# Key-part ring in the additive attention: who fills it, how many blocks per copy, and its semaphore counts

A Trainium2 kernel in raw Bass, reviewed for correctness before it was run.

## The reference

~~~python
import numpy as np
import jax
import jax.numpy as jnp
def _softmax(x, axis=-1):
    return jax.nn.softmax(x, axis=axis)
def _gelu(x):
    return jax.nn.gelu(x, approximate=True)
def _silu(x):
    return jax.nn.silu(x)
def _sigmoid(x):
    return jax.nn.sigmoid(x)
def _layernorm(x, axis=-1, eps=1e-5):
    m = jnp.mean(x, axis=axis, keepdims=True)
    v = jnp.var(x, axis=axis, keepdims=True)
    return (x - m) / jnp.sqrt(v + eps)
def _scatter_add(tgt, idx, src, axis=0):
    return tgt.at[idx].add(src)
def _segment_sum(src, seg, n):
    return jax.ops.segment_sum(src, seg, n)
kernel_name = 'mk_conv_attn_hybrid_d2_conv_nchw128_ebcd05'
def setup_inputs(seed: int = 0):
    np.random.seed(seed)
    _w = jnp.asarray
    def _rec_inputs():
        import jax
        import jax.numpy as jnp
        _gk = jax.random.key(seed)
        x = -0.0005207 + 1.001 * jax.random.normal(jax.random.fold_in(_gk, 1), (4, 128, 64, 64), jnp.float32)
        return x
    x = _rec_inputs()
    def _L0_conv_setup():
        import jax, jax.numpy as jnp
        import numpy as np
        def _prelu(x, a):
            return jnp.where(x >= 0, x, a * x)
        def _conv1x1(x, w, b, a):
            y = jnp.einsum('oc,nchw->nohw', w, x) + b[None, :, None, None]
            return _prelu(y, a)
        key = jax.random.key(seed)
        ks = jax.random.split(key, 8)
        N, C, H, W = (4, 128, 64, 64)
        Cr = C // 2
        sC = 1.0 / np.sqrt(C)
        x = jax.random.normal(ks[0], (N, C, H, W), dtype=jnp.float32)
        w1 = jax.random.normal(ks[1], (Cr, C), dtype=jnp.float32) * sC
        b1 = jnp.zeros((Cr,), dtype=jnp.float32)
        a1 = jnp.asarray(0.25, dtype=jnp.float32)
        w2 = jax.random.normal(ks[2], (Cr, C), dtype=jnp.float32) * sC
        b2 = jnp.zeros((Cr,), dtype=jnp.float32)
        a2 = jnp.asarray(0.25, dtype=jnp.float32)
        wa = jax.random.normal(ks[3], (C, C), dtype=jnp.float32) * sC
        ba = jnp.zeros((C,), dtype=jnp.float32)
        aa = jnp.asarray(0.25, dtype=jnp.float32)
        return {'x': x, 'w1': w1, 'b1': b1, 'a1': a1, 'w2': w2, 'b2': b2, 'a2': a2, 'wa': wa, 'ba': ba, 'aa': aa}
    _L0_conv_all = _L0_conv_setup()
    _L0_conv_in = {k: v for k, v in _L0_conv_all.items() if k in ('w1', 'b1', 'a1', 'w2', 'b2', 'a2', 'wa', 'ba', 'aa', )}
    del _L0_conv_all
    def _L1_attn_setup():
        import jax, jax.numpy as jnp
        import numpy as np
        B, S, H, A = (8, 1024, 128, 16)
        key = jax.random.key(seed)
        ks = jax.random.split(key, 5)
        scale = 1.0 / np.sqrt(2 * H)
        return {'x': jax.random.normal(ks[0], (B, S, H), dtype=jnp.float32), 'W1': jax.random.normal(ks[1], (2 * H, A), dtype=jnp.float32) * scale, 'b1': jax.random.normal(ks[2], (A,), dtype=jnp.float32) * scale, 'w2': jax.random.normal(ks[3], (A, 1), dtype=jnp.float32) * (1.0 / np.sqrt(A)), 'b2': jax.random.normal(ks[4], (1,), dtype=jnp.float32) * (1.0 / np.sqrt(A))}
    _L1_attn_all = _L1_attn_setup()
    _L1_attn_in = {k: v for k, v in _L1_attn_all.items() if k in ('W1', 'b1', 'w2', 'b2', )}
    del _L1_attn_all
    def _L1_ffn_setup():
        import jax, jax.numpy as jnp
        import numpy as np
        B, S, D, E, H, O, K = (512, 2048, 128, 64, 512, 128, 8)
        key = jax.random.key(seed)
        k0, k1, k2, k3 = jax.random.split(key, 4)
        x = jax.random.normal(k0, (B, S, D), dtype=jnp.float32)
        gate_w = jax.random.normal(k1, (E, D), dtype=jnp.float32) * (1.0 / np.sqrt(D))
        gate_b = jnp.zeros((E,), dtype=jnp.float32)
        weight1 = jax.random.uniform(k2, (E, D + 1, H), dtype=jnp.float32, minval=-1.0, maxval=1.0) * (1.0 / np.sqrt(D + 1))
        weight2 = jax.random.uniform(k3, (E, H + 1, O), dtype=jnp.float32, minval=-1.0, maxval=1.0) * (1.0 / np.sqrt(H + 1))
        return {'x': x, 'gate_w': gate_w, 'gate_b': gate_b, 'weight1': weight1, 'weight2': weight2}
    _L1_ffn_all = _L1_ffn_setup()
    _L1_ffn_in = {k: v for k, v in _L1_ffn_all.items() if k in ('gate_w', 'gate_b', 'weight1', 'weight2', )}
    del _L1_ffn_all
    return {
        "x": x,
        "L0_conv_w1": _L0_conv_in["w1"],
        "L0_conv_b1": _L0_conv_in["b1"],
        "L0_conv_a1": _L0_conv_in["a1"],
        "L0_conv_w2": _L0_conv_in["w2"],
        "L0_conv_b2": _L0_conv_in["b2"],
        "L0_conv_a2": _L0_conv_in["a2"],
        "L0_conv_wa": _L0_conv_in["wa"],
        "L0_conv_ba": _L0_conv_in["ba"],
        "L0_conv_aa": _L0_conv_in["aa"],
        "L1_attn_W1": _L1_attn_in["W1"],
        "L1_attn_b1": _L1_attn_in["b1"],
        "L1_attn_w2": _L1_attn_in["w2"],
        "L1_attn_b2": _L1_attn_in["b2"],
        "L1_ffn_gate_w": _L1_ffn_in["gate_w"],
        "L1_ffn_gate_b": _L1_ffn_in["gate_b"],
        "L1_ffn_weight1": _L1_ffn_in["weight1"],
        "L1_ffn_weight2": _L1_ffn_in["weight2"],
    }
def reference(x, L0_conv_w1, L0_conv_b1, L0_conv_a1, L0_conv_w2, L0_conv_b2, L0_conv_a2, L0_conv_wa, L0_conv_ba, L0_conv_aa, L1_attn_W1, L1_attn_b1, L1_attn_w2, L1_attn_b2, L1_ffn_gate_w, L1_ffn_gate_b, L1_ffn_weight1, L1_ffn_weight2):
    import jax
    import jax.numpy as jnp
    def _L0_conv_ref(x, w1, b1, a1, w2, b2, a2, wa, ba, aa):
        import jax, jax.numpy as jnp
        import numpy as np
        def _prelu(x, a):
            return jnp.where(x >= 0, x, a * x)
        def _conv1x1(x, w, b, a):
            y = jnp.einsum('oc,nchw->nohw', w, x) + b[None, :, None, None]
            return _prelu(y, a)
        N, C, H, W = x.shape
        HW = H * W
        e1 = _conv1x1(x, w1, b1, a1).reshape(N, -1, HW)
        e2 = _conv1x1(x, w2, b2, a2).reshape(N, -1, HW)
        asm = _conv1x1(x, wa, ba, aa).reshape(N, C, HW)
        score = jnp.einsum('nci,ncj->nij', e1, e2)
        score = jax.nn.softmax(score, axis=2)
        out = jnp.einsum('nij,ncj->nci', score, asm)
        return out.reshape(N, C, H, W)
    def _L1_attn_ref(x, W1, b1, w2, b2):
        import jax, jax.numpy as jnp
        import numpy as np
        B, S, H, A = (8, 1024, 128, 16)
        h = x.shape[-1]
        f = jnp.einsum('bih,ha->bia', x, W1[:h])
        g = jnp.einsum('bjh,ha->bja', x, W1[h:])
        t = jnp.tanh(f[:, :, None, :] + g[:, None, :, :] + b1)
        scores = jnp.einsum('bija,a->bij', t, w2[:, 0]) + b2[0]
        n_seq = x.shape[1]
        flag = jnp.tril(jnp.ones((n_seq, n_seq), dtype=x.dtype), -1)[None, :, :]
        e = jnp.exp(scores) * flag
        denom = jnp.sum(e, axis=-1, keepdims=True) + 1e-10
        w = e / denom
        return jnp.einsum('bij,bjh->bih', w, x)
    def _L1_ffn_ref(x, gate_w, gate_b, weight1, weight2):
        import jax, jax.numpy as jnp
        import numpy as np
        B, S, D, E, H, O, K = (512, 2048, 128, 64, 512, 128, 8)
        Bn, Sn, Dn = x.shape
        logits = jnp.einsum('bsd,ed->bse', x, gate_w) + gate_b
        probs = jax.nn.softmax(logits, axis=1)
        vals, idx = jax.lax.top_k(probs.transpose(0, 2, 1), K)
        topv = vals.transpose(0, 2, 1)
        topi = idx.transpose(0, 2, 1)
        flat_idx = topi.reshape(Bn, K * E)
        gathered = jnp.take_along_axis(x, flat_idx[:, :, None], axis=1)
        gathered = gathered.reshape(Bn, K, E, Dn)
        pooled = jnp.einsum('bked,bke->bed', gathered, topv)
        ones = jnp.ones((E, Bn, 1), dtype=x.dtype)
        h = jnp.concatenate([pooled.transpose(1, 0, 2), ones], axis=-1)
        h = jax.nn.gelu(jnp.einsum('ebd,edh->ebh', h, weight1), approximate=False)
        h = jnp.concatenate([h, ones], axis=-1)
        out = jnp.einsum('ebh,eho->ebo', h, weight2)
        out = out.transpose(1, 0, 2)
        weighted = jnp.einsum('beo,bke->bkeo', out, topv).reshape(Bn, K * E, O)
        outputs = jnp.zeros((Bn, Sn, O), dtype=x.dtype)
        outputs = outputs.at[jnp.arange(Bn)[:, None], flat_idx].add(weighted)
        return outputs
    def _gn(v, G=32, eps=1e-5):
        B_, C_, H_, W_ = v.shape
        g = v.reshape(B_, G, C_ // G, H_, W_)
        m = jnp.mean(g, axis=(2, 3, 4), keepdims=True)
        s = jnp.var(g, axis=(2, 3, 4), keepdims=True)
        return ((g - m) / jnp.sqrt(s + eps)).reshape(v.shape)
    def _ln_c(v, eps=1e-6):
        m = jnp.mean(v, axis=1, keepdims=True)
        s = jnp.var(v, axis=1, keepdims=True)
        return (v - m) / jnp.sqrt(s + eps)
    def _ln_t(v, eps=1e-5):
        m = jnp.mean(v, axis=-1, keepdims=True)
        s = jnp.var(v, axis=-1, keepdims=True)
        return (v - m) / jnp.sqrt(s + eps)
    def _to_tokens(v):
        B_, C_, H_, W_ = v.shape
        return v.reshape(B_, C_, H_ * W_).transpose(0, 2, 1)
    def _from_tokens(t, like):
        B_, C_, H_, W_ = like.shape
        return t.transpose(0, 2, 1).reshape(B_, C_, H_, W_)
    x = x + _L0_conv_ref(_gn(x), L0_conv_w1, L0_conv_b1, L0_conv_a1, L0_conv_w2, L0_conv_b2, L0_conv_a2, L0_conv_wa, L0_conv_ba, L0_conv_aa)
    t = _to_tokens(x)
    t = t + _L1_attn_ref(_ln_t(t), L1_attn_W1, L1_attn_b1, L1_attn_w2, L1_attn_b2)
    t = t + _L1_ffn_ref(_ln_t(t), L1_ffn_gate_w, L1_ffn_gate_b, L1_ffn_weight1, L1_ffn_weight2)
    x = _from_tokens(t, x)
    return x
_drawn_inputs = setup_inputs
def setup_inputs(seed=0):
    import zlib
    import numpy as np
    out = dict(_drawn_inputs(seed))
    spreads = {'L0_conv_b1': (0.0, 0.1),
     'L0_conv_b2': (0.0, 0.1),
     'L0_conv_ba': (0.0, 0.1),
     'L1_ffn_gate_b': (0.0, 0.1)}
    factors = {'L1_attn_b1': 8.0, 'L1_ffn_gate_w': 8.0, 'L1_ffn_weight1': 8.0, 'L1_ffn_weight2': 8.0}
    for name, (base, spread) in spreads.items():
        noise = np.random.default_rng([zlib.crc32(name.encode()), seed]).standard_normal(out[name].shape)
        drawn = base * np.exp(spread * noise) if base else spread * noise
        out[name] = jnp.asarray(drawn.astype(out[name].dtype))
    for name, factor in factors.items():
        out[name] = (out[name] * factor).astype(out[name].dtype)
    return out
~~~

## The kernel before

This version passed the check below.

Parts that the change does not touch are left out, as marked.

~~~python
import concourse.bass as bass
from concourse import mybir
from contextlib import ExitStack
BATCH, CH, TOK = 4, 128, 4096
HALF = CH // 2
CHUNK = 512
NCH = TOK // CHUNK
BLK = 128
NBLK = TOK // BLK
PER = CHUNK // BLK
AH = 16
KEYS = CH // AH
UNITS = 4
EXP, HID, OUT = 64, 512, 128
GRP = EXP // 4
PAIR = 2
PPC = NBLK // PAIR
PAIRS = NCH * PPC
SKIP = 2
GN_EPS, LN_EPS, DEN_EPS = 1e-5, 1e-5, 1e-10
_COLS = [("ident", 128), ("gmat", 128), ("tri", 128), ("w12", 128), ("wa", 128), ("gw", 64), ("w1a", 128),
         ("w1b", 8 * 128), ("w2k", 4 * 32), ("ba", 128), ("b12", 1), ("a12", 1), ("b1", 1), ("b2", 1),
# ... lines 23 to 27 left out
NPACK = _n
def blocks_before(c):
    return PER * c * (c + 1) // 2
NB = blocks_before(NCH)
class Block:
    def __init__(self, n, c, jb, diag, first, last):
        self.n, self.c, self.jb, self.diag, self.first, self.last = n, c, jb, diag, first, last
        self.off = 0 if diag is None else BLK * diag
        self.par = self.ring = None
def each_block(eng, emit):
    prev = None
    for c in range(NCH):
        n0, full = blocks_before(c), PER * c
        def blk(jb, ring, diag=None):
            x = Block(n0 + jb, c, jb, diag, isinstance(jb, int) and jb == 0, diag == PER - 1)
            x.par, x.ring = ring % 2, ring
            return x
        if full:
# ... lines 46 to 60 left out
def hybrid_kernel(nc, x, pack, sel, w1, w2, b1all, b2all, out, y2_dram, p_dram, eo_dram):
    f32, bf16 = mybir.dt.float32, mybir.dt.bfloat16
    ALU = mybir.AluOpType
    ACT = mybir.ActivationFunctionType
    AXX = mybir.AxisListType.X
    mm = nc.tensor.matmul
    ctx = ExitStack()
    with ctx:
        def sb(name, shape):
            return ctx.enter_context(nc.sbuf_tensor(name, shape, f32))
        def sem(name):
            return ctx.enter_context(nc.semaphore(name))
        PK = sb("packed", [128, NPACK])
        X = sb("residual", [128, TOK])
        XN = sb("normed_channels", [128, TOK])
        E1 = sb("e1_and_minus_max", [HALF + 1, TOK])
        E2 = sb("e2", [HALF, TOK])
        VT = sb("asm_tokens", [128, NBLK, 128])
        XT = sb("normed_tokens", [128, NBLK, 128])
        F = sb("query_part", [128, TOK])
        SA = sb("conv_prob_sums", [128, TOK])
        S = sb("tanh_slots", [128, UNITS, 4, CHUNK])
        PROB = sb("conv_probs", [128, 2, PAIR, CHUNK])
        E2R = sb("e2_and_ones_ring", [HALF + 1, 2, PAIR * BLK])
        VR = sb("asm_ring", [128, 2, PAIR * 128])
        EB = sb("exp_scores", [128, 2, CHUNK])
        DS = sb("exp_sums", [128, 2, CHUNK])
        ACCS = sb("context_copy", [128, CHUNK])
        RD = sb("recip_denominator", [128, CHUNK])
        B = sb("key_part", [128, TOK // KEYS])
        BR = sb("key_part_ring", [128, PER, CH // KEYS])
        XR = sb("value_ring", [128, PER, 128])
        ONES = sb("ones", [128, 128])
        MX = sb("row_max", [128, NBLK, 4])
        M1 = sb("row_max_all", [128, NBLK])
        NM = sb("rows", [NBLK, 128])
        ST = sb("stats", [128, NBLK, 6])
        MV = sb("mean_var", [128, NBLK, 2])
        RS = sb("rstd", [128, NBLK])
        SM = sb("small", [128, 16])
        TOP = sb("top8", [EXP, 8])
        PL = sb("pooled", [128, EXP, BATCH])
        T1 = sb("tmp_low", [128, CHUNK])
        T2 = sb("tmp_high", [128, CHUNK])
        flat = S[:, :, :, :].rearrange("p a b c -> p (a b c)")
        CA = XN[:, :]
        half = XN[:, :].bitcast(bf16)
        E1P, E2H = half[:, 0:TOK], half[:, TOK:2 * TOK]
        E2M = flat[:, 0:TOK // 2].bitcast(bf16)
        XC2 = VT[:, :, :].rearrange("p a b -> p (a b)")
        PT = flat[:, 0:NBLK * EXP].rearrange("p (k e) -> p k e", e=EXP)
        LOG, REM, SELP = E1[0:EXP, :], E2[0:EXP, :], F[0:EXP, :]
        W1G = SA[:, :].rearrange("p (s e h) -> p s e h", s=2, e=4)
        W2G = XN[:, :].rearrange("p (s e c o) -> p s e c o", s=2, e=4, c=4)
        SELB = XC2[0:EXP, 2048:4096]
        B1A = PROB[0:EXP, 0, 0, :]
        B2A = PROB[0:EXP, 0, 1, 0:OUT]
        HS = X[:, 0:HID]
        HT = X[:, 1024:1536].rearrange("p (c m) -> p c m", c=4)
        ES = VT[:, 0:GRP, :]
        EO = XT[0:EXP, 0:BATCH, :]
        YF = [F[:, :], flat[:, 0:TOK]]
        PF = [E1[0:EXP, :], E2[0:EXP, :]]
        PS = ctx.enter_context(nc.psum_tensor("ps", [128, 8, 512], f32))
        ACC, DEN, PVB = PS[:, 4, :], PS[:, 5, :], PS[:, 6, :]
        def pk(k, rows=128):
            a, z = _AT[k]
            return PK[0:rows, a:z]
        w1b = pk("w1b").rearrange("p (r m) -> p r m", r=KEYS)
        w2k = pk("w2k").rearrange("p (k m) -> p k m", k=4)
        s_const = sem("consts_loaded")
        s_ones = sem("ones_set")
        s_x = sem("x_to_norm_loaded")
        s_xr = sem("x_residual_loaded")
        s_y2 = sem("y2_saved")
        s_p = sem("probs_saved")
        s_alone = sem("waits_alone")
        s_v = sem("vector_step")
        s_chst = sem("channel_stats_ready")
        s_chsq = sem("channel_squares_ready")
        s_gv = sem("group_variance_ready")
        s_gd = sem("group_stddev_ready")
        s_lv = sem("token_variance_ready")
        s_ld = sem("token_stddev_ready")
        s_xn = sem("gn_ready")
        s_wr = [sem(f"work_bank_ready{i}") for i in range(2)]
        s_wf = [sem(f"work_bank_free{i}") for i in range(2)]
        s_ea = sem("projections_ready")
        s_eh = sem("e_high_parts_ready")
        s_em = sem("e_middle_parts_ready")
        s_mxq = sem("max_scores_ready")
        s_mxd = sem("max_scores_used")
        s_m1 = sem("row_max_ready")
        s_nm = sem("minus_max_ready")
        s_nmr = sem("minus_max_row_loaded")
        s_cz = sem("conv_sums_cleared")
        s_cr = sem("conv_rings_ready")
        s_qk = sem("conv_scores_ready")
        s_pe = sem("conv_probs_ready")
        s_pv = sem("conv_probs_used")
        s_pt1 = sem("conv_pair_summed")
        s_ps = sem("conv_sums_added")
        s_ca = sem("conv_numerator_added")
        s_rr = sem("recip_rows_ready")
        s_rrl = sem("recip_row_loaded")
        s_cm = sem("conv_scaled")
        s_cx = sem("conv_residual_added")
        s_xt = sem("tokens_ready")
        s_kr = sem("query_and_key_parts_ready")
        s_br = sem("key_ring_ready")
        s_vr = sem("value_ring_ready")
        s_sum = sem("sums_ready")
        s_th = sem("tanh_ready")
        s_tu = sem("tanh_used")
        s_ex = sem("exp_ready")
        s_mk = sem("exp_masked")
        s_ep = sem("exp_used_by_product")
        s_es = sem("exp_used_by_sum")
        s_dc = sem("context_chunk_ready")
        s_da = sem("context_copied")
        s_dd = sem("denominator_used")
        s_dx = sem("context_added")
        s_lx = sem("gate_max_ready")
        s_le = sem("gate_exp_ready")
        s_sp = sem("selected_ready")
        s_pt = sem("selected_tokens_ready")
        s_pl = sem("pooled_ready")
        s_ec = sem("expert_consts_loaded")
        s_w = [sem(f"ffn_weights_loaded{i}") for i in range(2)]
        s_wu = sem("ffn_weights_used")
        s_h = sem("ffn_hidden_ready")
        s_g = sem("ffn_gelu_ready")
        s_ht = sem("ffn_hidden_transposed")
        s_htc = sem("ffn_hidden_copied")
        s_oc = sem("ffn_out_copied")
        s_eo = sem("expert_out_saved")
        s_eol = sem("expert_out_loaded")
        s_fl = [sem(f"final_inputs_loaded{i}") for i in range(2)]
        s_fm = sem("final_product_ready")
        s_fa = sem("final_added")
        s_out = [sem(f"out_saved{i}") for i in range(2)]
        SECTIONS = {
            "prep": [("gn", 2), ("e", 2 * NCH), ("max", 1)],
            "ln": [("t", NCH), ("c", NCH), ("f", NCH), ("b", 1)],
            "gate": [("t", NCH), ("c", NCH), ("l", NCH), ("p", 4), ("pl", 1)],
            "fin": [("den", 1), ("row", 1), ("bc", NCH)],
        }
        def uses(section, step, i):
            n = 0
            for name, count in SECTIONS[section]:
                if name == step:
                    break
                n += count + (count == 1 and name not in ("den", "row"))
            n += i
            lone, at = [], 0
            for name, count in SECTIONS[section]:
                at += count
                if count == 1 and name not in ("den", "row"):
                    lone.append(at)
                    at += 1
            return n % 2, sum(1 for k in range(n % 2, n, 2) if k not in lone)
        def total(*sections):
            return [sum(TOTALS[k][p] for k in sections) for p in range(2)]
        TOTALS = {}
        for k, steps in SECTIONS.items():
            TOTALS[k] = [0, 0]
            for name, count in steps:
                for i in range(count):
                    TOTALS[k][uses(k, name, i)[0]] += 1
        PRO, ITER = total("prep", "fin"), total("ln", "prep", "gate", "fin")
        def before(section, b, p):
            first = isinstance(b, int) and b == 0
            if section == "prep":
                return 0 if first else (b - 1) * ITER[p] + PRO[p] + total("ln")[p]
            if section == "fin":
                return total("prep")[p] if first else (b - 1) * ITER[p] + PRO[p] + total("ln", "prep", "gate")[p]
            n = b * ITER[p] + PRO[p]
            if section == "gate":
                last = isinstance(b, int) and b == BATCH - 1
                n = n + (total("ln") if last else total("ln", "prep"))[p]
            return n
        def bank(section, step, i=0):
            return PS[:, 6 + uses(section, step, i)[0], :]
        def used(section, step, i=0):
            return s_wf[uses(section, step, i)[0]]
        def written(section, step, i=0):
            return s_wr[uses(section, step, i)[0]]
# ... lines 248 to 290 left out
        def _(sp):
# ... lines 292 to 298 left out
            def rows(dram, b):
                return dram[b] if isinstance(b, int) else dram[bass.ds(b, 1), :, :].rearrange("a c t -> (a c) t")
            def conv_alone():
                pass
# ... lines 303 to 327 left out
                    .then_inc(s_w[g % 2], 16)
                for q in range(4):
                    sp.dma_start(W2G[:, g % 2, q, :, :], w2[4 * g + q, 0:HID, :].rearrange("(c p) o -> p c o", p=128))\
                        .then_inc(s_w[g % 2], 16)
            sp.wait_ge(s_oc, GRP)
            eo_v = eo_dram.rearrange("b (g q) o -> q b g o", q=4)
            for q in range(4):
                sp.dma_start(eo_v[q], ES[32 * q:32 * q + BATCH, :, :]).then_inc(s_eo, 16)
            sp.wait_ge(s_p, BATCH * 16)
            for b in range(BATCH):
                i = b % 2
                if b >= 2:
                    sp.wait_ge(s_out[i], 16)
                sp.dma_start(YF[i], y2_dram[b]).then_inc(s_fl[i], 16)
                sp.dma_start(PF[i], p_dram[b]).then_inc(s_fl[i], 16)
                if b == 0:
                    sp.wait_ge(s_eo, 64)
                    sp.dma_start(EO, eo_dram.rearrange("b e o -> e b o")).then_inc(s_eol, 16)
                if b >= 1:
                    sp.wait_ge(s_fa, NCH * b)
                    sp.dma_start(out[b - 1], YF[1 - i]).then_inc(s_out[1 - i], 16)
            sp.wait_ge(s_fa, NCH * BATCH)
            sp.dma_start(out[BATCH - 1], YF[(BATCH - 1) % 2]).then_inc(s_out[(BATCH - 1) % 2], 16)
            sp.wait_ge(s_out[0], 32)
            sp.wait_ge(s_out[1], 32)
        @block.gpsimd
        def _(pool):
            pool.memset(ONES[:, :], 1.0).then_inc(s_ones, 1)
            pool.wait_ge(s_ones, 1)
            pool.memset(E2R[HALF:HALF + 1, :, :], 1.0).then_inc(s_ones, 1)
            pool.sem_inc(s_wf[0], 1)
            pool.sem_inc(s_wf[1], 1)
            pool.sem_inc(s_pv, 2)
            pool.sem_inc(s_ps, 2)
            for s_one in (s_pe, s_ca, s_da, s_dd):
                pool.sem_inc(s_one, 1)
            pool.sem_inc(s_tu, UNITS)
            pool.sem_inc(s_ep, 4)
            pool.sem_inc(s_es, 2)
            def prep(b):
                wait_alone(pool, s_m1, b + 1)
                if not (isinstance(b, int) and b == 0):
                    wait_alone(pool, s_cx, b * NCH)
                pool.memset(CA, 0.0).then_inc(s_cz, 1)
                pool.memset(SA[:, :], 0.0).then_inc(s_cz, 1)
                pool.wait_ge(s_cz, 2 * b + 2)
            def rings(b, p, slot):
                wait_alone(pool, s_pv, b * PAIRS + p + 1)
                kc = cols(p)[1]
                pool.tensor_copy(E2R[0:HALF, slot % 2, :], E2[:, bass.ds(kc, PAIR * BLK)])
                pool.tensor_copy(VR[:, slot % 2, :], XC2[:, bass.ds(kc, PAIR * BLK)]).then_inc(s_cr, 1)
            def conv_sum(b, p, slot):
                pool.wait_ge(s_pe, b * PAIRS + p + 2)
                pool.wait_ge(s_ps, b * PAIRS + p + 2)
                pool.tensor_tensor(T2[:, :], PROB[:, slot % 2, 0, :], PROB[:, slot % 2, 1, :], ALU.add).then_inc(s_pt1, 1)
                pool.wait_ge(s_pt1, b * PAIRS + p + 1)
                sc = SA[:, bass.ds(cols(p)[0], CHUNK)]
                pool.tensor_tensor(sc, sc, T2[:, :], ALU.add).then_inc(s_ps, 1)
            def conv_alone():
                pool.wait_ge(s_ea, 1)
                def pair(p, slot, first):
                    rings(0, p, slot)
                    if not first:
                        conv_sum(0, p - 1, slot - 1)
                alone_pairs(pool, pair)
                conv_sum(0, PAIRS - 1, 3)
            def finalize(b):
                pass
            def norm(b):
                pass
            def attend(b, conv):
                pool.wait_ge(s_kr, b + 1)
                def step(cur, prev):
                    p = beside(cur) if conv else None
                    if cur is not None:
                        n = b * NB + cur.n
                        wait_alone(pool, s_ep, n + 1)
                        pool.tensor_copy(BR[:, cur.ring, :], B[:, bass.ds(cur.jb * 16, 16)]).then_inc(s_br, 1)
                        pool.tensor_copy(XR[:, cur.ring, :],
                                         XT[:, bass.ds(cur.jb, 1), :].rearrange("p a c -> p (a c)")).then_inc(s_vr, 1)
                    if p is not None:
                        rings(b + 1, p, cur.ring)
                    if prev is not None:
                        m = b * NB + prev.n
                        if prev.diag is None:
                            pool.wait_ge(s_ex, m + 1)
                        else:
                            pool.wait_ge(s_mk, b * NBLK + PER * prev.c + prev.diag + 1)
                        w = CHUNK - prev.off
                        dst = DS[:, prev.c % 2, prev.off:CHUNK]
                        if prev.first:
                            wait_alone(pool, s_es, m + 2)
                            pool.tensor_copy(dst, EB[:, prev.par, 0:w]).then_inc(s_es, 1)
                        else:
                            pool.wait_ge(s_es, m + 2)
                            pool.tensor_tensor(dst, dst, EB[:, prev.par, 0:w], ALU.add).then_inc(s_es, 1)
                        q = beside(prev) if conv else None
                        if q is not None:
                            conv_sum(b + 1, q, prev.ring)
                each_block(pool, step)
            def gate(b):
                pass
            schedule(pool, prep, conv_alone, finalize, norm, attend, gate)
        @block.scalar
        def _(act):
            def conv_exp(b, p, slot, banks):
                act.wait_ge(s_qk, b * PAIRS + p + 1)
                act.wait_ge(s_pv, b * PAIRS + p + 1)
                act.wait_ge(s_ps, b * PAIRS + p + 1)
                nc.scalar.activation(PROB[:, slot % 2], PS[:, banks:banks + PAIR, :], ACT.Exp).then_inc(s_pe, 1)
            def prep(b):
                act.wait_ge(s_gv, b + 1)
                nc.scalar.activation(SM[:, 4:5], SM[:, 3:4], ACT.Sqrt).then_inc(s_gd, 1)
                act.wait_ge(s_ea, b + 1)
                nc.scalar.copy(E1P[0:HALF, :], E1[0:HALF, :]).then_inc(s_eh, 1)
                nc.scalar.copy(E2H[0:HALF, :], E2[:, :]).then_inc(s_eh, 1)
                nc.scalar.copy(E2H[HALF:, :], E2[:, :]).then_inc(s_eh, 1)
            def conv_alone():
                alone_pairs(act, lambda p, slot, first: conv_exp(0, p, slot, 2 - 2 * (slot % 2)))
            def finalize(b):
                pass
            def layer_norm(section, b, j, dst):
                act.wait_ge(s_lv, 2 * b + 1 + j)
                nc.scalar.activation(RS[:, :], RS[:, :], ACT.Sqrt).then_inc(s_ld, 1)
                for ch in range(NCH):
                    bank_ready(act, section, b, "c", ch)
                    nc.scalar.copy(dst[:, CHUNK * ch:CHUNK * ch + CHUNK], bank(section, "c", ch)).then_inc(used(section, "c", ch), 1)
            def norm(b):
                layer_norm("ln", b, 0, XN)
                for ch in range(NCH):
                    bank_ready(act, "ln", b, "f", ch)
                    nc.scalar.activation(F[:, CHUNK * ch:CHUNK * ch + CHUNK], bank("ln", "f", ch), ACT.Identity,
                                         bias=pk("b1")).then_inc(used("ln", "f", ch), 1)
                bank_ready(act, "ln", b, "b")
                nc.scalar.copy(B[:, :], bank("ln", "b")).then_inc(used("ln", "b"), 1)
            def attend(b, conv):
                def finish(prev):
                    m = b * NB + prev.n
                    w = CHUNK - prev.off
                    act.wait_ge(s_tu, UNITS * m + 2 * UNITS)
                    act.wait_ge(s_ep, m + 3)
                    act.wait_ge(s_es, m + 1)
                    nc.scalar.activation(EB[:, prev.par, 0:w], PS[:, prev.par, 0:w], ACT.Exp,
                                         bias=pk("b2")).then_inc(s_ex, 1)
                def step(cur, prev):
                    for k in range(UNITS if cur is not None else 0):
                        n = b * NB + cur.n
                        w = CHUNK - cur.off
                        act.wait_ge(s_sum, UNITS * n + k + 1)
                        nc.scalar.activation(S[:, k, :, 0:w], S[:, k, :, 0:w], ACT.Tanh).then_inc(s_th, 1)
                        if k == 1 and prev is not None:
                            finish(prev)
                    if cur is None:
                        finish(prev)
                    p = beside(cur) if conv else None
                    if p is not None:
                        conv_exp(b + 1, p, cur.ring, 2)
                each_block(act, step)
            def gate(b):
# ... lines 487 to 496 left out
        def _(pe):
# ... lines 498 to 504 left out
            def prep(b):
# ... lines 506 to 523 left out
                with pe.Fori(0, 4) as h:
                    for ib in range(NBLK):
                        if ib >= 2:
                            wait_alone(pe, s_mxd, b * (4 * NBLK) + h * NBLK + (ib - 1))
                        for u in range(2):
                            for e2 in (E2H, E2M):
                                last = mm(PS[:, 2 * (ib % 2) + u, :], E1P[:, BLK * ib:BLK * ib + BLK],
                                          e2[:, bass.ds(h * 1024 + 512 * u, 512)], start=(e2 is E2H), stop=(e2 is E2M))
                        last.then_inc(s_mxq, 1)
                    wait_alone(pe, s_mxd, b * (4 * NBLK) + h * NBLK + NBLK)
# ... lines 534 to 536 left out
            def scores(b, p, slot, banks):
# ... lines 538 to 543 left out
                for u in range(PAIR):
                    last = mm(PS[:, banks + u, :], E2R[:, slot % 2, BLK * u:BLK * u + BLK], E1[:, bass.ds(qc, CHUNK)],
                              start=True, stop=True)
                last.then_inc(s_qk, 1)
# ... lines 548 to 592 left out
            def attend(b, conv):
                def finish(prev):
                    m = b * NB + prev.n
                    w = CHUNK - prev.off
                    if prev.diag is None:
# ... lines 598 to 601 left out
                    if prev.first:
                        pe.wait_ge(s_da, b * NCH + prev.c + 1)
                    mm(ACC[:, prev.off:CHUNK], XR[:, prev.ring, :], EB[:, prev.par, 0:w],
                       start=prev.first, stop=True, skip_group_check=True).then_inc(s_ep, 1)
                    if prev.last:
# ... lines 607 to 609 left out
                def step(cur, prev):
# ... lines 611 to 615 left out
                    if p1 is not None:
                        values(b + 1, p1, prev.ring)
                    n = b * NB + cur.n
                    w = CHUNK - cur.off
                    for k in range(UNITS):
# ... lines 621 to 625 left out
                        if k == 1 and p is not None:
                            scores(b + 1, p, cur.ring, 2)
                        if k == 2 and prev is not None:
                            finish(prev)
# ... lines 630 to 699 left out
        def _(dve):
            v = nc.vector
            STEPS = {"prep": 35, "fin": 1, "norm": 17, "attend": 16, "gate": 22}
# ... lines 703 to 723 left out
            def prep(b):
# ... lines 725 to 768 left out
                with dve.Fori(0, 4) as h:
                    for ib in range(NBLK):
                        dve.wait_ge(s_mxq, b * (4 * NBLK) + h * NBLK + (ib + 1))
                        v.tensor_reduce(MX[:, ib, bass.ds(h, 1)], PS[:, 2 * (ib % 2):2 * (ib % 2) + 2, :]
                                        .rearrange("p u n -> p (u n)"), AXX, ALU.max).then_inc(s_mxd, 1)
                dve.wait_ge(s_mxd, b * (4 * NBLK) + 4 * NBLK)
# ... lines 775 to 778 left out
                dve.sem_inc(used("prep", "max"), 1)
                assert at["prep"] == STEPS["prep"], at
            def conv_add(b, p):
                dve.wait_ge(s_pv, b * PAIRS + p + 3)
                dve.wait_ge(s_ca, b * PAIRS + p + 1)
                cc = CA[:, bass.ds(cols(p)[0], CHUNK)]
                v.tensor_tensor(cc, cc, PVB, ALU.add).then_inc(s_ca, 1)
            def conv_alone():
                dve.wait_ge(s_cz, 2)
                def pair(p, slot, first):
                    if not first:
                        conv_add(0, p - 1)
                alone_pairs(dve, pair)
                conv_add(0, PAIRS - 1)
            def finalize(b):
                link = linker("fin", b)
                bank_ready(dve, "fin", b, "den")
                v.reciprocal(M1[:, :], bank("fin", "den")[:, 0:NBLK]).then_inc(used("fin", "den"), 1)
                bank_ready(dve, "fin", b, "row")
                link(v.tensor_copy(NM[:, :], bank("fin", "row")[0:NBLK, 0:128]))
                dve.sem_inc(s_rr, 1)
                dve.sem_inc(used("fin", "row"), 1)
                dve.wait_ge(s_xr, 16 * b + 16)
                for ch in range(NCH):
                    t = slice(CHUNK * ch, CHUNK * ch + CHUNK)
                    bank_ready(dve, "fin", b, "bc", ch)
                    v.tensor_tensor(CA[:, t], CA[:, t], bank("fin", "bc", ch), ALU.mult).then_inc(used("fin", "bc", ch), 1)
                    bank_read(dve, "fin", b, "bc", ch)
                    v.tensor_tensor(X[:, t], X[:, t], CA[:, t], ALU.add).then_inc(s_cx, 1)
                assert at["fin"] == STEPS["fin"], at
            def layer_norm(section, b, j, link):
                for ch in range(NCH):
                    bank_ready(dve, section, b, "t", ch)
                    y = bank(section, "t", ch)
                    for u in range(PER):
                        last = v.bn_stats(ST[:, PER * ch + u, :], y[:, BLK * u:BLK * u + BLK])
                    link(last)
                    v.tensor_copy(XT[:, PER * ch:PER * ch + PER, :],
                                  y.rearrange("p (u c) -> p u c", u=PER)).then_inc(used(section, "t", ch), 1)
                    for u in range(PER):
                        last = v.bn_aggr(MV[:, PER * ch + u, :], ST[:, PER * ch + u, :])
                    link(last)
                bank_read(dve, section, b, "t", NCH - 2)
                bank_read(dve, section, b, "t", NCH - 1)
                v.tensor_scalar(RS[:, :], MV[:, :, 1], LN_EPS, None, ALU.add).then_inc(s_lv, 1)
                dve.wait_ge(s_ld, 2 * b + 1 + j)
                link(v.reciprocal(RS[:, :], RS[:, :]))
                for i in range(NBLK):
                    v.tensor_scalar(XT[:, i, :], XT[:, i, :], MV[:, i, 0:1], RS[:, i:i + 1], ALU.subtract, ALU.mult)\
                        .then_inc(s_xt, 1)
            def norm(b):
                link = linker("norm", b)
                dve.wait_ge(s_cx, (b + 1) * NCH)
                layer_norm("ln", b, 0, link)
                bank_read(dve, "ln", b, "f", NCH - 2)
                bank_read(dve, "ln", b, "f", NCH - 1)
                bank_read(dve, "ln", b, "b")
                dve.sem_inc(s_kr, 1)
                assert at["norm"] == STEPS["norm"], at
            def attend(b, conv):
                link = linker("attend", b)
                def normalize(c):
                    done = b * NCH + c
                    dve.wait_ge(s_dc, done + 1)
                    v.tensor_copy(ACCS[:, :], ACC).then_inc(s_da, 1)
                    v.tensor_scalar(RD[:, :], DEN, DEN_EPS, None, ALU.add).then_inc(s_dd, 1)
                    dve.wait_ge(s_da, done + 2)
                    dve.wait_ge(s_dd, done + 2)
                    link(v.reciprocal(RD[:, :], RD[:, :]))
                    link(v.tensor_tensor(T1[:, :], ACCS[:, :], RD[:, :], ALU.mult))
                    xc = X[:, CHUNK * c:CHUNK * c + CHUNK]
                    v.tensor_tensor(xc, xc, T1[:, :], ALU.add).then_inc(s_dx, 1)
                def step(cur, prev):
                    if cur is not None:
                        n = b * NB + cur.n
                        w = CHUNK - cur.off
                        q0 = CHUNK * cur.c + cur.off
                        dve.wait_ge(s_br, n + 1)
                        for k in range(UNITS):
                            dve.wait_ge(s_tu, UNITS * n + k + 1)
                            for q in range(4):
                                last = v.tensor_scalar(S[:, k, q, 0:w], F[:, q0:q0 + w],
                                                       BR[:, cur.ring, 4 * q + k:4 * q + k + 1], None, ALU.add)
                            last.then_inc(s_sum, 1)
                    if prev is not None and prev.diag is not None:
                        dve.wait_ge(s_ex, b * NB + prev.n + 1)
                        e = EB[:, prev.par, 0:BLK]
                        v.tensor_tensor(e, e, pk("tri"), ALU.mult).then_inc(s_mk, 1)
                    p = beside(prev) if conv and prev is not None else None
                    if p is not None:
                        conv_add(b + 1, p)
                    if prev is not None and prev.last:
                        normalize(prev.c)
                if conv:
                    dve.wait_ge(s_cz, 2 * b + 4)
                each_block(dve, step)
                dve.wait_ge(s_dx, (b + 1) * NCH)
                assert at["attend"] == STEPS["attend"], at
            def gate(b):
                link = linker("gate", b)
                layer_norm("gate", b, 1, link)
                for ch in range(NCH):
                    bank_ready(dve, "gate", b, "l", ch)
                    v.tensor_scalar(LOG[:, CHUNK * ch:CHUNK * ch + CHUNK], bank("gate", "l", ch)[0:EXP, :],
                                    pk("gb", EXP), None, ALU.add).then_inc(used("gate", "l", ch), 1)
                bank_read(dve, "gate", b, "l", NCH - 2)
                bank_read(dve, "gate", b, "l", NCH - 1)
                link(v.tensor_reduce(SM[0:EXP, 4:5], LOG, AXX, ALU.max))
                v.tensor_scalar(SM[0:EXP, 5:6], SM[0:EXP, 4:5], -1.0, None, ALU.mult).then_inc(s_lx, 1)
                dve.wait_ge(s_le, b + 1)
                link(v.reciprocal(SM[0:EXP, 7:8], SM[0:EXP, 6:7]))
                link(v.tensor_scalar(LOG, LOG, SM[0:EXP, 7:8], None, ALU.mult), alone=True)
                link(v.max(TOP[:, :], LOG), alone=True)
                link(v.match_replace(REM, TOP[:, :], LOG, 0.0))
                v.tensor_tensor(SELP, LOG, REM, ALU.subtract).then_inc(s_sp, 1)
                for t in range(4):
                    bank_ready(dve, "gate", b, "p", t)
                    v.tensor_copy(PT[:, 8 * t:8 * t + 8, :], bank("gate", "p", t).rearrange("p (k e) -> p k e", e=EXP))\
                        .then_inc(used("gate", "p", t), 1)
                bank_read(dve, "gate", b, "p", 2)
                bank_read(dve, "gate", b, "p", 3)
                dve.sem_inc(s_pt, 4)
                bank_ready(dve, "gate", b, "pl")
                v.tensor_copy(PL[:, :, bass.ds(b, 1)], bank("gate", "pl")[:, 0:EXP][:, :, None]).then_inc(used("gate", "pl"), 1)
                bank_read(dve, "gate", b, "pl")
                dve.sem_inc(s_pl, 1)
                assert at["gate"] == STEPS["gate"], at
            dve.wait_ge(s_const, 16)
            schedule(dve, prep, conv_alone, finalize, norm, attend, gate)
            for g in range(GRP):
                dve.wait_ge(s_ht, g + 1)
                if g >= 1:
                    dve.wait_ge(s_wu, g)
                v.tensor_copy(HT, PS[:, 2, :].rearrange("p (c m) -> p c m", c=4)).then_inc(s_htc, 1)
                dve.wait_ge(s_wu, g + 1)
                v.tensor_copy(ES[:, g, :], PS[:, 4 + g % 2, 0:OUT]).then_inc(s_oc, 1)
            for b in range(BATCH):
                for ch in range(NCH):
                    i = NCH * b + ch
                    dve.wait_ge(s_fm, i + 1)
                    yc = YF[b % 2][:, CHUNK * ch:CHUNK * ch + CHUNK]
                    v.tensor_tensor(yc, yc, PS[:, i % 2, :], ALU.add).then_inc(s_fa, 1)
def kernel(**inputs):
    import numpy as np
    import concourse.bacc as _bacc
    from concourse import mybir as _mybir
    from concourse.bass_utils import run_bass_kernel_spmd as _run
    a = {k: np.ascontiguousarray(v) for k, v in inputs.items()}
    pack = np.zeros((128, NPACK), np.float32)
    def put(name, value, rows=128):
        s, e = _AT[name]
        pack[0:rows, s:e] = value
    put("ident", np.eye(128, dtype=np.float32))
    put("gmat", np.kron(np.eye(32, dtype=np.float32), np.full((4, 4), 0.25, np.float32)))
    put("tri", np.triu(np.ones((128, 128), np.float32), 1))
# ... lines 934 to 937 left out
    put("w1a", np.tile(W1[0:128], (1, 8)))
# ... lines 939 to 949 left out
    put("b1", np.tile(a["L1_attn_b1"], 8)[:, None])
# ... lines 951 to 964 left out
    args = [nc.dram_tensor(f"in_{k}", v.shape, f32, kind="ExternalInput").ap() for k, v in arrays.items()]
    args.append(nc.dram_tensor("out_0", (BATCH, CH, TOK), f32, kind="ExternalOutput").ap())
    args.append(nc.dram_tensor("y2_scratch", (BATCH, CH, TOK), f32, kind="Internal").ap())
    args.append(nc.dram_tensor("p_scratch", (BATCH, EXP, TOK), f32, kind="Internal").ap())
    args.append(nc.dram_tensor("eo_scratch", (BATCH, EXP, OUT), f32, kind="Internal").ap())
# ... lines 970 to 973 left out
~~~

## The change

The change takes the per-block copy of sixteen key columns from B into BR off GpSimd and gives it to VectorE, the only engine that reads BR. One copy at ring slot 0 now brings in the columns of four consecutive key blocks, so three of every four copies and one cross-engine wait per block go away. The semaphore s_br now counts groups of PER blocks, and VectorE waits on its own copy before using the columns as per-partition scalars.

~~~diff
--- before.py
+++ after.py
@@ -166,9 +166,9 @@
         s_cm = sem("conv_scaled")
         s_cx = sem("conv_residual_added")
         s_xt = sem("tokens_ready")
         s_kr = sem("query_and_key_parts_ready")
-        s_br = sem("key_ring_ready")
+        s_br = sem("key_parts_copied")
         s_vr = sem("value_ring_ready")
         s_sum = sem("sums_ready")
         s_th = sem("tanh_ready")
         s_tu = sem("tanh_used")
@@ -401,9 +401,8 @@
                     p = beside(cur) if conv else None
                     if cur is not None:
                         n = b * NB + cur.n
                         wait_alone(pool, s_ep, n + 1)
-                        pool.tensor_copy(BR[:, cur.ring, :], B[:, bass.ds(cur.jb * 16, 16)]).then_inc(s_br, 1)
                         pool.tensor_copy(XR[:, cur.ring, :],
                                          XT[:, bass.ds(cur.jb, 1), :].rearrange("p a c -> p (a c)")).then_inc(s_vr, 1)
                     if p is not None:
                         rings(b + 1, p, cur.ring)
@@ -852,9 +851,12 @@
                     if cur is not None:
                         n = b * NB + cur.n
                         w = CHUNK - cur.off
                         q0 = CHUNK * cur.c + cur.off
-                        dve.wait_ge(s_br, n + 1)
+                        if cur.ring == 0:
+                            v.tensor_copy(BR[:, :, :].rearrange("p u k -> p (u k)"),
+                                          B[:, bass.ds(cur.jb * 16, PER * 16)]).then_inc(s_br, 1)
+                            dve.wait_ge(s_br, (b * NB + cur.n) // PER + 1)
                         for k in range(UNITS):
                             dve.wait_ge(s_tu, UNITS * n + k + 1)
                             for q in range(4):
                                 last = v.tensor_scalar(S[:, k, q, 0:w], F[:, q0:q0 + w],
~~~

## The check

The check is the build for the chip, then a run in the instruction-level simulator with its race detector on. The run must end, and the outputs must be finite and agree with the reference within bounds. The ways it can end:

A. it passes
B. a data race: two accesses to the same memory (SBUF, PSUM or DRAM) that nothing orders, a PSUM bank conflict among them
C. a semaphore race: a wait that different increments can meet, or an increment or clear that is not ordered with a wait and can change what the wait sees
D. deadlock or hang: instructions wait on each other for ever, whether the build finds the cycle, the simulator stops, or the run times out
E. NaN or inf turns up in an output or on the way
F. wrong values: finite, but they differ from the reference by more than the check allows
G. a read of memory that was never written or still holds another tile's data, or an access out of bounds
H. the build refuses the kernel: no space, an operand or instruction that the hardware rules do not allow, or a check of the builder such as low-precision accumulation
I. the chip stops the program with an error

## The review, before the run

**BR, read after write.** The fill is `v.tensor_copy(BR..., B[:, bass.ds(cur.jb * 16, PER * 16)]).then_inc(s_br, 1)`. The readers are the sixteen `tensor_scalar` instructions of each block, which take `BR[:, cur.ring, 4 * q + k : ...]` as a pointer scalar. The Trainium skill (VectorE: DVE Perf Modes) warns that a per-partition scalar written by the preceding VectorE instruction is read stale without a semaphore. The wait on s_br after the copy closes that for slot 0. Slots 1 to 3 come later in the same queue, behind the same wait.

**Counts on s_br.**
- `blocks_before(c)` is 4c(c+1)/2, giving 0, 4, 12, 24 and so on, always a multiple of 4. NB is 144, or 36 groups per batch.
- At slot 0, `b * NB + cur.n` is therefore divisible by 4, and the wait asks for 36b + n/4 + 1. That is the number of copies issued so far, this one included.
- Batch 1, block 0 asks for 37; batch 3, block 140 asks for 144, the final total.
- Only VectorE increments or waits in the lines shown, so no foreign increment can meet the wait.
- This needs slot 0 to coincide with n % 4 == 0. `each_block` is partly hidden, but the existing four-deep reuse of XR under `s_ep, n + 1` already requires slots to cycle with n.

**Layout and bounds.** BR is [128, 4, 16], flattened to 64 columns. B is [128, 512]. BR[:, u, k] receives B[:, (jb + u) * 16 + k], the same value as before for block jb + u. The largest group start is jb = 28, so columns 448 to 511 are read, inside B. Both sides are fp32.

**BR, write after read.** This place deserves the least trust. The fill for block n follows block n-1's slot-3 reads with no wait that proves those reads complete. Previously GpSimd waited on s_ep for block n-4. Now reader and writer share one in-order queue, and the earlier instruction consumes its inputs before the later one writes. The hazard measured in the skill is read after write, not this direction. A detector demanding observed completion even here would report a race. The visible code gives no clean precedent, since the reuse of T1 in `normalize` is covered by waits on later VectorE instructions.

**B.** ScalarE writes it in `norm`, and VectorE passes `bank_read(dve, "ln", b, "b")` before `attend`, so the new reader sees finished data. ScalarE's next write of B follows its wait on s_lv of the next batch, which VectorE increments after these reads.

**Ordering that the old s_br supplied by the way.**
- S is reused under s_tu, which VectorE still waits for.
- The mask on EB follows s_ex; ScalarE waited for `s_ep, m + 3` and `s_es, m + 1` before writing EB.
- CA is covered by s_cz, s_pv and s_ca.
- XT is rewritten in `gate` after the last s_dc. PE's product consumes XR, whose copy from XT is signalled by s_vr, so GpSimd's reads are finished.
- T2 is next touched by VectorE after the convolution has drained through s_pv and the finalize banks, and E2 after it has drained through s_pv. None of these needs s_br.

**Deadlock.** VectorE loses a wait on GpSimd and gains one on its own earlier instruction. GpSimd still waits on `s_ep, n + 1` before filling XR. No new cycle appears.

**Build.** The remaining question is `//` on a symbolic batch and block number. The pair index p crosses query chunks at run time, so `cols(p)` very probably needs division or remainder already. VectorE already uses dynamic slices in `conv_add`. The asserted STEPS count `link` calls, and none was added.

**Numerics.** The same fp32 bits reach the same instructions. BR is written before its first read.

Chances: A 0.69, B 0.17, C 0.02, D 0.03, E 0.01, F 0.02, G 0.01, H 0.04, I 0.01.

Forecast: A.

## The result

The version failed with a data race.

~~~text
RaceCondition: Single-core race (core 0)
WRITE(key_part_ring) without proper synchronization with prior op READ(key_part_ring) which is DVE instruction #722, but this WRITE is only synchronized with DVE instructions through #721.
Prior Instruction I-18554 : DVE TensorScalarPtr wait:S[tanh_used]>=R[DVE_tmp_18551] out=[dt.float32@tanh_slots_set+4096:[[8192, 128], [1, 128]]] in=[dt.float32@query_part_set+384:[[4096, 128], [1, 128]], dt.float32@key_part_ring_set+50:[[64, 128], [1, 1]]] op0=AluOpType.add reverse0=False op1=AluOpType.bypass reverse1=False apply_transpose=False is_tensor_scalar_addr=False is_scalar_tensor_tensor=False is_tensor_tensor_scan=False negate_second_output=False 
Current Instruction I-18567 : DVE TensorCopy out=[dt.float32@key_part_ring_set:[[64, 128], [1, 64]]] in=[dt.float32@key_part_set:[[512, 128], [1, 64]]]  update:S[key_parts_copied]++1
~~~

## The repair

A later version passed the same check. Against the failing version:

~~~diff
--- before.py
+++ after.py
@@ -353,19 +353,19 @@
         @block.gpsimd
         def _(pool):
             pool.memset(ONES[:, :], 1.0).then_inc(s_ones, 1)
             pool.wait_ge(s_ones, 1)
             pool.memset(E2R[HALF:HALF + 1, :, :], 1.0).then_inc(s_ones, 1)
             pool.sem_inc(s_wf[0], 1)
             pool.sem_inc(s_wf[1], 1)
             pool.sem_inc(s_pv, 2)
             pool.sem_inc(s_ps, 2)
-            for s_one in (s_pe, s_ca, s_da, s_dd):
+            for s_one in (s_pe, s_ca, s_da, s_dd, s_sum):
                 pool.sem_inc(s_one, 1)
             pool.sem_inc(s_tu, UNITS)
             pool.sem_inc(s_ep, 4)
             pool.sem_inc(s_es, 2)
             def prep(b):
                 wait_alone(pool, s_m1, b + 1)
                 if not (isinstance(b, int) and b == 0):
                     wait_alone(pool, s_cx, b * NCH)
                 pool.memset(CA, 0.0).then_inc(s_cz, 1)
@@ -466,19 +466,19 @@
                     act.wait_ge(s_tu, UNITS * m + 2 * UNITS)
                     act.wait_ge(s_ep, m + 3)
                     act.wait_ge(s_es, m + 1)
                     nc.scalar.activation(EB[:, prev.par, 0:w], PS[:, prev.par, 0:w], ACT.Exp,
                                          bias=pk("b2")).then_inc(s_ex, 1)
                 def step(cur, prev):
                     for k in range(UNITS if cur is not None else 0):
                         n = b * NB + cur.n
                         w = CHUNK - cur.off
-                        act.wait_ge(s_sum, UNITS * n + k + 1)
+                        act.wait_ge(s_sum, UNITS * n + k + 2)
                         nc.scalar.activation(S[:, k, :, 0:w], S[:, k, :, 0:w], ACT.Tanh).then_inc(s_th, 1)
                         if k == 1 and prev is not None:
                             finish(prev)
                     if cur is None:
                         finish(prev)
                     p = beside(cur) if conv else None
                     if p is not None:
                         conv_exp(b + 1, p, cur.ring, 2)
                 each_block(act, step)
@@ -847,18 +847,19 @@
                     link(v.tensor_tensor(T1[:, :], ACCS[:, :], RD[:, :], ALU.mult))
                     xc = X[:, CHUNK * c:CHUNK * c + CHUNK]
                     v.tensor_tensor(xc, xc, T1[:, :], ALU.add).then_inc(s_dx, 1)
                 def step(cur, prev):
                     if cur is not None:
                         n = b * NB + cur.n
                         w = CHUNK - cur.off
                         q0 = CHUNK * cur.c + cur.off
                         if cur.ring == 0:
+                            dve.wait_ge(s_sum, UNITS * n + 1)
                             v.tensor_copy(BR[:, :, :].rearrange("p u k -> p (u k)"),
                                           B[:, bass.ds(cur.jb * 16, PER * 16)]).then_inc(s_br, 1)
                             dve.wait_ge(s_br, (b * NB + cur.n) // PER + 1)
                         for k in range(UNITS):
                             dve.wait_ge(s_tu, UNITS * n + k + 1)
                             for q in range(4):
                                 last = v.tensor_scalar(S[:, k, q, 0:w], F[:, q0:q0 + w],
                                                        BR[:, cur.ring, 4 * q + k:4 * q + k + 1], None, ALU.add)
                             last.then_inc(s_sum, 1)
~~~

## Which parts matter

Each of these was run through the same check:

- only the part of the repair at lines 362 to 362 (from `for s_one in (s_pe, s_ca, s_da, s_dd):`) of the failing version: failed with a data race ("RaceCondition: Single-core race (core 0) / WRITE(tanh_slots) without proper synchronization with prior op WRITE(tanh_slots) which is Activation instruction #155, but this WRITE is only synchronized with Activation instructions through #153. / Prior Instruction I-3702 : ACT Activation wait:S[sums_ready]>=R[Activation_tmp_3699] out=[dt.float32@tanh_slots_set:[[8192, 128], [1, 2048]]] in=[dt.float32@tanh_slots_set:[[8192, 128], [1, 2048]], 0, 1, 0] func=ActivationFunctionType.Tanh  update:S[tanh_ready]++1")
- only the part of the repair at lines 475 to 475 (from `act.wait_ge(s_sum, UNITS * n + k + 1)`) of the failing version: failed with a data race, as before
- only the part of the repair at lines 856 to 856 (from `v.tensor_copy(BR[:, :, :].rearrange("p u k -> p (u k)"),`) of the failing version: deadlocked ("DeadlockException: Deadlock detected! / simulate(): machine quiescent with 23 timeline(s) still parked — deadlock: /   core 0 I-18434: parked on SemWait { wait: SyncWait { sync_type: semaphore, id: 143, ant_name: Some("sums_ready"), wait_mode: sem_ge_reg, wait_value: None, wait_reg: Some("DVE_tmp_18431") }, receive_overhead_ns: 7 }")
- the repair without its part at lines 362 to 362 (from `for s_one in (s_pe, s_ca, s_da, s_dd):`) of the failing version: deadlocked ("DeadlockException: Deadlock detected! / simulate(): machine quiescent with 23 timeline(s) still parked — deadlock: /   core 0 I-18434: parked on SemWait { wait: SyncWait { sync_type: semaphore, id: 143, ant_name: Some("sums_ready"), wait_mode: sem_ge_reg, wait_value: None, wait_reg: Some("DVE_tmp_18431") }, receive_overhead_ns: 7 }")
- the repair without its part at lines 475 to 475 (from `act.wait_ge(s_sum, UNITS * n + k + 1)`) of the failing version: failed with a data race ("RaceCondition: Single-core race (core 0) / WRITE(tanh_slots) without proper synchronization with prior op WRITE(tanh_slots) which is Activation instruction #155, but this WRITE is only synchronized with Activation instructions through #153. / Prior Instruction I-3702 : ACT Activation wait:S[sums_ready]>=R[Activation_tmp_3699] out=[dt.float32@tanh_slots_set:[[8192, 128], [1, 2048]]] in=[dt.float32@tanh_slots_set:[[8192, 128], [1, 2048]], 0, 1, 0] func=ActivationFunctionType.Tanh  update:S[tanh_ready]++1")
- the repair without its part at lines 856 to 856 (from `v.tensor_copy(BR[:, :, :].rearrange("p u k -> p (u k)"),`) of the failing version: failed with a data race, as before

## Why

**The fault.** One VectorE copy fills all four slots of BR at once: `v.tensor_copy(BR[:, :, :].rearrange("p u k -> p (u k)"),`. It is the next access of BR after block n-1 used slot 3, and no wait before it shows that those reads have finished. The new wait on s_br comes after the copy, so it orders the later reads behind the copy but not the copy behind the earlier reads.

**Decoding the message.**
- The prior read is at `key_part_ring_set+50`. As 50 = 3·16 + 2, it is slot 3 with 4q + k = 2, so q = 0 and k = 2.
- Its output at +4096 is 2·2048, which is unit 2, q = 0 of S.
- F at +384 with width 128 gives chunk 0, `off` 384, so the block is the fourth diagonal one, n = 3 in its batch.
- The copy reads B from offset 0, so jb = 0. The next slot-0 block is the first of chunk 1, n = 4, since `blocks_before(1)` is 4.

**Why "through #721".** The latest proof VectorE holds comes from the mask in block 3's step: `dve.wait_ge(s_ex, b * NB + prev.n + 1)`, where prev is block 2. ScalarE issues that exponential in `finish(prev)` at `if k == 1`, after it has waited for the sums of block 3, unit 1. VectorE thus learns that its own work is done through the last sum of unit 1, which fits #721. The first sum of unit 2 is #722, the instruction named. The reads of units 2 and 3 are not covered. The s_tu wait at unit 3 reaches only block 2's units.

The old code copied one slot per block on GpSimd behind `wait_alone(pool, s_ep, n + 1)`. With four initial counts, that wait proves the product of block n-4 is done, and block n-4 was the last user of that slot.

**The repair.** The ordering comes from `dve.wait_ge(s_sum, UNITS * n + 1)` before the copy. Sums increment s_sum once per unit, 4n times before block n. With one count given at the start, 4n + 1 is reached exactly when the last sum of block n-1 completes. This orders the copy behind every earlier read of BR; it does not merely hide the report.

The other two edits support that wait:
- The initial count (`s_sum` added to the tuple) makes 4n + 1 reachable. Without it VectorE waits, before the loop holding `last.then_inc(s_sum, 1)`, for a count that only that later loop can add. The wait alone, and the repair without the count, both deadlocked on `sums_ready`.
- ScalarE's `+ 1` becoming `+ 2` absorbs the count. With the count but not the shift, Tanh may start one unit before its sums are written. Both such runs raced on `tanh_slots`.

The shift alone still gave a data race, and so did the repair without the VectorE wait. All three edits are needed together in this form.

**Not settled.** Waiting for `UNITS * n` with no initial count and no shift asks for the same completions and would be smaller; not run. Two alternating groups of four slots might also remove the race, since s_tu already covers older blocks; not run.

## On a chip

Nothing shown settles whether the chip would be harmed. The Trainium skill page "VectorE: DVE Perf Modes" measures stale data for a read after a write on this engine, not for a write after a read; it calls the pipeline flush after each operation no data-visibility fence and says that a next instruction that is not held starts earlier, so safety by queue order is not established either.

## The review in hindsight

The review found the exact pair: "The fill for block n follows block n-1's slot-3 reads with no wait that proves those reads complete." It even said that a detector demanding completion would report a race. It then gave B 0.17 and forecast A.

The step that went wrong is "the earlier instruction consumes its inputs before the later one writes". That was assumed; the hazard that the page it cited measures is the other direction, which is no proof of safety for this one.

A later sentence, "The visible code gives no clean precedent", passes over two near precedents. On GpSimd, `conv_sum` puts `pool.wait_ge(s_ps, b * PAIRS + p + 2)` before it writes T2. With two initial counts, that proves the previous add, T2's last reader on the same engine, has completed. `attend` likewise puts `wait_alone(pool, s_es, m + 2)` before rewriting DS. These waits do other work as well, but they show same-engine reuse behind observed completion.

The frontier could also have been counted: at the fill that was reported, the s_ex wait reaches unit 1 of the preceding block, leaving eight reads of slot 3 uncovered.

## What to carry to other kernels

When a copy moves onto the engine that reads its target, the cross-engine wait that covered reuse of the buffer no longer precedes the copy. Find a wait before the new write that proves the last read complete; a wait after the write covers only the other direction, and the run here did not accept queue order in its place.

When several slots are merged into one fill, recount the reuse distance from the slot read last: here it fell from four blocks to one. If a semaphore gets an initial count to make a new wait reachable, shift every other wait on it by the same amount.
